# A change to a kernel

A Trainium2 kernel in raw Bass. Each change is traced through the code before it is run; then its result is given, and at the end why.

## The inputs

From the reference program:

~~~python
kernel_name = 'mk_early_fusion_d2_tok_img256_r4_ecc6dc'
~~~

The reference program's inputs, by name, type and shape:

~~~text
x: float32 [8, 1, 1024, 64]
txt: float32 [8, 32, 64]
L0_tok_d_gamma_batched: float32 [1024, 1024]
L0_tok_Wq: float32 [64, 64]
L0_tok_bq: float32 [64]
L0_tok_Wk: float32 [64, 64]
L0_tok_bk: float32 [64]
L0_tok_Wv: float32 [64, 64]
L0_tok_bv: float32 [64]
L0_tok_Wo: float32 [64, 64]
L0_tok_bo: float32 [64]
L0_tok_prelu_a: float32 []
L0_attn_qkv_w: float32 [64, 192]
L0_attn_qkv_b: float32 [192]
L0_attn_proj_w: float32 [64, 64]
L0_attn_proj_b: float32 [64]
L0_attn_rpb_table: float32 [127, 8]
L0_ffn_gate_w: float32 [64, 16]
L0_ffn_gate_b: float32 [16]
L0_ffn_w1: float32 [16, 64, 128]
L0_ffn_b1: float32 [16, 128]
L0_ffn_w2: float32 [16, 128, 64]
L0_ffn_b2: float32 [16, 64]
L0_ffn_gamma: float32 [64]
L0_ffn_beta: float32 [64]
L1_attn_Wq: float32 [64, 64]
L1_attn_Wkv: float32 [128, 64]
L1_attn_Wproj: float32 [64, 64]
L1_attn_bproj: float32 [64]
L1_ffn_ln1_w: float32 [64]
L1_ffn_ln2_w: float32 [64]
L1_ffn_wq: float32 [64, 64]
L1_ffn_wk: float32 [32, 64]
L1_ffn_wv: float32 [32, 64]
L1_ffn_wo: float32 [64, 64]
L1_ffn_router_w: float32 [8, 64]
L1_ffn_w1: float32 [8, 170, 64]
L1_ffn_w2: float32 [8, 64, 170]
L1_ffn_w3: float32 [8, 170, 64]
~~~

## The kernel

This version passes the check below. Parts that the changes do not touch are left out, as marked.

~~~python
from contextlib import ExitStack
import numpy as np
import concourse.bass as bass
from concourse import mybir
F32 = mybir.dt.float32
BF16 = mybir.dt.bfloat16
U32 = mybir.dt.uint32
ALU = mybir.AluOpType
ACT = mybir.ActivationFunctionType
AX = mybir.AxisListType
P = 128
B = 8
TX = 1024
TT = 32
N = TX + TT
C = 64
NT = 9
FULL = 8
NPAD = NT * P
BANK = 512
TH = N // 3
# ... lines 22 to 24 left out
class Names:
    def __init__(self, nc, ctx, const, stage):
        self.nc, self.ctx, self.const, self.stage = nc, ctx, const, stage
        self.side = ("left", "right")[const["building"] % 2]
# ... lines 29 to 37 left out
def enter(eng, const, who):
# ... lines 39 to 48 left out
    if who == "pe":
        left = const["psum_left"].get(no - 1)
        if left is not None:
            left(eng)
# ... lines 53 to 57 left out
def tidy(pool, const):
# ... lines 59 to 66 left out
    for n in numbers:
        if runs and runs[-1].stop == n:
            runs[-1] = range(runs[-1].start, n + 1)
        else:
            runs.append(range(n, n + 1))
# ... lines 72 to 74 left out
def ahead(sp, const):
    no = const["no"]
    fetch = const["fetch"].pop(no + 1, None)
    if fetch is None:
# ... lines 79 to 86 left out
def first_loads(sp, const):
    fetch = const["fetch"].pop(const["no"], None)
    if fetch is not None:
        fetch(sp)
def early(eng, const, who, slot):
    no = const["no"]
    parts = const["early"].get((no + 1, who), {})
    if slot in parts:
# ... lines 95 to 100 left out
        parts.pop(slot)(eng)
def not_early(eng, const, who):
    for _, part in sorted(const["early"].pop((const["no"], who), {}).items(), key=lambda x: x[0]):
        part(eng)
# ... lines 105 to 116 left out
def at_least(eng, sem, value):
    if not isinstance(value, int) or value > 0:
        eng.wait_ge(sem, value)
def by_two(eng, step):
    step(0, 0, True, False)
    for it in range(0, (B - 2) // 2):
# ... lines 123 to 126 left out
    for it in range(0, (B - 2) // 2):
# ... lines 128 to 133 left out
def token_mix(nc, a, const, ps, h_out):
# ... lines 135 to 139 left out
    with ExitStack() as ctx:
# ... lines 141 to 212 left out
        def _(pe):
# ... lines 214 to 232 left out
            def values(b, par):
                pe.wait_ge(S["k_made"], b + 1)
                for m in range(nt // 2):
                    for r in range(2):
                        mm = pe.matmul(ps[:, SIDE + r, m * C:(m + 1) * C], xT[half(r), m * P:(m + 1) * P],
                                       wf[half(r), V0:V0 + C], start=True, stop=True)
                mm.then_inc(S["v_mm"], 1)
# ... lines 240 to 245 left out
            def scores(b, i, last):
                if i == nt:
                    if last:
                        return
                    b, i = b + 1, 0
                par, n = b % 2, b * nt + i
                if i == 0:
                    pe.wait_ge(S["q_made"], b + 1)
                    pe.wait_ge(S["k_made"], b + 1)
                at_least(pe, S["g_made"], n - 1)
                for r in range(2):
                    mm = pe.matmul(ps[:, 2 * (n % 2) + r, :], k[half(r), par, i % 2, (i // 2) * P:(i // 2 + 1) * P],
                                   q[half(r), par, :], start=True, stop=True)
                mm.then_inc(S["s_mm"], 1)
# ... lines 260 to 269 left out
            def step(b, par, first, last):
                for i in range(nt):
                    scores(b, i + 1, last)
                    if not last:
                        if i == place["k"]:
                            keys(b + 1, 1 - par)
                        if i == place["v"]:
                            values(b + 1, 1 - par)
                    weigh(b, i)
                    if not last:
                        if i == place["x_turn"]:
                            x_turn(b + 1, 1 - par)
                        if i == place["q"]:
                            queries(b + 1, 1 - par)
                    if not first and i == place["y_turn"]:
                        y_turn(b - 1, 1 - par)
# ... lines 286 to 306 left out
            values(0, 0)
# ... lines 308 to 311 left out
            scores(0, 0, False)
# ... lines 313 to 338 left out
            def step(b, par, first, last):
                if not first:
                    end(b - 1, 1 - par)
                if not last:
                    x_turned(b + 1)
                if not first:
                    end_rows(b - 1, 1 - par)
                if not last:
                    projected(b + 1, 1 - par)
# ... lines 348 to 364 left out
        def _(dve):
            enter(dve, const, "dve")
            def values(b, par):
                dve.wait_ge(S["v_mm"], b + 1)
                at_least(dve, S["pv_mm"], (b - 1) * nt)
                dve.tensor_tensor(v[:, par, :, :].rearrange("p (m r) c -> p r m c", r=2),
                                  ps[:, SIDE:SIDE + 2, 0:nt // 2 * C].rearrange("p r (m c) -> p r m c", c=C),
                                  bv[:, :].unsqueeze(1).unsqueeze(1).broadcast_to([P, 2, nt // 2, C]), ALU.add)\
                    .then_inc(S["v_made"], 1)
# ... lines 374 to 379 left out
            def step(b, par, first, last):
                for i in range(nt):
                    n = b * nt + i
                    dve.wait_ge(S["s_mm"], n + 1)
                    at_least(dve, S["pv_mm"], n - 1)
                    dve.tensor_tensor(g[:, 2 * (n % 2):2 * (n % 2) + 2, :], ps[:, 2 * (n % 2):2 * (n % 2) + 2, :],
                                      gamT[:, i, :].rearrange("p (r n) -> p r n", r=2), ALU.mult).then_inc(S["g_made"], 1)
                    if not first and i == place["activate"]:
                        activate(b - 1, 1 - par)
                if not last:
                    values(b + 1, 1 - par)
# ... lines 391 to 399 left out
            values(0, 0)
# ... lines 401 to 453 left out
        def parts(x, m, slot0, n, step=1):
# ... lines 455 to 727 left out
            def step(b, par):
                for m in range(NB):
                    if b > 0 and m < 4:
                        copy_queries(b - 1, m)
                    if b > 0 and m == 4:
                        copy_last(b - 1, 1 - par)
                    difference(b, par, m)
                if b == 0:
                    measure(dve, 2, 0)
                if b + 2 < B:
                    norm(dve, b + 2, par)
                for m in range(NB):
                    low(b, m)
                if b + 3 < B:
                    measure(dve, b + 3, 1 - par)
                if b in (4, 5, 6):
                    early(dve, const, "dve", b - 3)
# ... lines 745 to 753 left out
def attend_causal(nc, a, const, ps, qt_d, kt_d, v_d, vt_d, o_d):
    stage = "cau"
    U = 4
    PPB = kt_d.shape[1]
    pairs = B * PPB
# ... lines 759 to 762 left out
    RING, MRING, QT = 4, 3, 3
    groups = []
    for t in range(3):
        q0 = t * TH
        part = [(i, max(0, i * P - q0) if i >= 2 else 0) for i in range(FULL) if i * P < q0 + TH]
        groups += [(t, part[n:n + 2]) for n in range(0, len(part), 2)]
        if TX < q0 + TH:
            groups.append((t, [(None, max(0, TX - q0))]))
    NG, NU = len(groups), sum(len(g) for _, g in groups)
    first_unit = [sum(len(g) for _, g in groups[:n]) for n in range(NG)]
    group_of = [n for n, (_, g) in enumerate(groups) for _ in g]
    third_last = [max(n for n, (t, _) in enumerate(groups) if t == x) for x in range(3)]
# ... lines 775 to 781 left out
    side = ([("max", 1, m) for m in range(AHEAD, NM)] + [("max", 2, m) for m in range(BETWEEN)]
            + [("turn", 1, w) for w in range(QT)] + [("max", 2, m) for m in range(BETWEEN, AHEAD)])
    assert len(side) % MRING == 0
    cut = [len(side) * c // NU for c in range(NU + 1)]
    with ExitStack() as ctx:
# ... lines 787 to 799 left out
        (set_up, mpart_set, ms_set, mask_set, s_mm, p_made, pv_mm, o_cp, mx_mm, mx_red, m_row, m_hi, m_r1, m_mid, c_made,
         t_mm, t_cp) = nm.sems(
            "set_up", "mpart_set", "ms_set", "mask_set", "s_mm", "p_made", "pv_mm", "o_cp", "mx_mm", "mx_red", "m_row", "m_hi",
            "m_r1", "m_mid", "c_made", "t_mm", "t_cp")
# ... lines 804 to 806 left out
        IT = pairs // U
# ... lines 808 to 812 left out
        def body(eng, step):
            for it in range(0, IT - 1):
                step(it, False)
            step(IT - 1, True)
# ... lines 817 to 835 left out
        def _(sp):
# ... lines 837 to 840 left out
            for it in range(1, IT):
                for u in range(U):
                    sp.wait_ge(pv_mm, (it * U + u + 1 - U) * NG)
# ... lines 844 to 846 left out
        def _(pool):
# ... lines 848 to 856 left out
            def step(it):
                for u in range(U):
                    pool.wait_ge(o_cp, (it * U + u + 1) * 3)
                    for g in range(4):
                        s, par = g // 2, g % 2
                        bi, pp = pair_of(it, u)
                        r = (2 * pp + s) * DV
                        dst = o_d[bi, par, r:r + DV, :].rearrange("b p n -> (b p) n")
                        pool.dma_start(dst, o[32 * g:32 * g + DV, u % 2, :]).then_inc(stored[u % 2], 16)
# ... lines 866 to 868 left out
        def _(pe):
# ... lines 870 to 872 left out
            def ring_free(pos, k, last):
                kind, ahead, n = side[pos - MRING]
                pair = k + ahead - (pos < MRING)
                if kind == "turn":
                    pe.wait_ge(t_cp, pair * QT + n + 1)
                elif last:
                    pe.wait_ge(mx_red, min(pair * NM + n + 1, pairs * NM))
                else:
                    pe.wait_ge(mx_red, pair * NM + n + 1)
            def max_scores(m, u, slot):
# ... lines 883 to 885 left out
                if s is not None:
# ... lines 887 to 899 left out
            def turn(w, slot):
                bank = ps[:, 4 + slot, :].bitcast(BF16)
                if w == QT - 1:
# ... lines 903 to 907 left out
            def side_step(it, u, pos, last):
# ... lines 909 to 917 left out
                if kind == "max":
                    max_scores(n, slot, pos % MRING)
                else:
                    turn(n, pos % MRING)
            pe.wait_ge(loads[0], NL)
            for m in range(AHEAD):
                if m >= MRING:
                    pe.wait_ge(mx_red, m - MRING + 1)
                max_scores(m, 0, m % MRING)
            for pos in range(len(side)):
                side_step(-1, U - 1, pos, False)
            def scores(it, u, g, last):
                t, parts = groups[g]
                for c, (i, off) in enumerate(parts):
# ... lines 932 to 935 left out
                    tile = FULL if i is None else i
# ... lines 937 to 939 left out
                    for s in range(2):
                        at, r0 = (bank, TT * s) if i is None else (bank + s, 0)
# ... lines 942 to 949 left out
            def values(it, u, g):
                t, parts = groups[g]
                n0 = u * NU + first_unit[g]
                if g == 0 or third_last[t - 1] == g - 1:
                    pe.wait_ge(o_cp, (it * U + u) * 3 + t)
                of_third = [x for tt, part in groups if tt == t for x, _ in part]
                for c, (i, off) in enumerate(parts):
                    pe.wait_ge(p_made, it * U * NU + n0 + c + 1)
                    r = (n0 + c) % RING
                    for s in range(2):
                        cg = 2 * s + (0 if i is None else i % 2)
                        mine = [x for x in of_third if (0 if x is None else x % 2) == cg % 2]
                        if i is None:
                            mm = pe.matmul(ps[32 * cg:32 * cg + 32, 7, off:TH], vt[:, u, s, :], p[0:2 * TT, r, 0, off:TH],
                                           start=mine[0] == i, stop=mine[-1] == i)
                        else:
                            mm = pe.matmul(ps[32 * cg:32 * cg + 32, 7, off:TH], v[:, u, i, s, :], p[:, r, s, off:TH],
                                           start=mine[0] == i, stop=mine[-1] == i)
                mm.then_inc(pv_mm, 1)
            def step(it, last):
                for u in range(U):
                    for g in range(NG):
                        if u == 0 and g == 0:
                            pe.wait_ge(t_cp, (it * U + 1) * QT)
                            scores(it, 0, 0, last)
                        if g + 1 < NG:
                            scores(it, u, g + 1, last)
                        elif u + 1 < U:
                            pe.wait_ge(t_cp, (it * U + u + 2) * QT)
                            scores(it, u + 1, 0, last)
                        values(it, u, g)
            body(pe, step)
        @block.scalar
        def _(act):
            enter(act, const, "act")
            def turned(k, u, w):
                bank = ps[:, 4 + side.index(("turn", 1, w)) % MRING, :].bitcast(BF16)
                act.wait_ge(t_mm, k * QT + w + 1)
                if w == QT - 1:
# ... lines 989 to 992 left out
                cp.then_inc(t_cp, 1)
            def step(it, last):
                def out_third(u, t):
                    act.wait_ge(pv_mm, (it * U + u) * NG + third_last[t] + 1)
                    if t == 0:
                        act.wait_ge(stored[u % 2], (it * (U // 2) + u // 2) * 64)
                    act.activation(o[:, u % 2, t * TH:(t + 1) * TH], ps[:, 7, 0:TH], ACT.Identity).then_inc(o_cp, 1)
                pending = None
                for u in range(U):
                    for g, (t, parts) in enumerate(groups):
                        for c, (i, off) in enumerate(parts):
                            n = u * NU + first_unit[g] + c
                            act.wait_ge(s_mm, it * U * NU + n + 1)
                            if n >= RING:
                                old = n - RING
                                act.wait_ge(pv_mm, it * U * NG + (old // NU) * NG + group_of[old % NU] + 1)
                            else:
                                act.wait_ge(pv_mm, it * U * NG)
                            bank = 2 * (n % 2)
                            if i is None:
# ... lines 1013 to 1016 left out
                            if not (last and u == U - 1):
                                for w in range(QT):
                                    if cut[n % NU] <= side.index(("turn", 1, w)) < cut[n % NU + 1]:
                                        turned(it * U + u + 1, (u + 1) % U, w)
                        if pending is not None:
                            out_third(*pending)
                            pending = None
                        if g == third_last[t]:
                            pending = (u, t)
                out_third(*pending)
            for w in range(QT):
                turned(0, 0, w)
            body(act, step)
        @block.vector
        def _(dve):
# ... lines 1032 to 1034 left out
            dve.wait_ge(ms_set, 1)
            dve.wait_ge(mpart_set, 1)
            def make(k, u):
                for m, (s, j, i, k0, w) in enumerate(maxes):
                    place = (m - AHEAD if m >= AHEAD else side.index(("max", 2, m))) % MRING
                    dve.wait_ge(mx_mm, k * NM + m + 1)
                    if s is None:
                        red = dve.tensor_reduce(mpart[0:2 * TT, j, 0, i:i + 1], ps[0:2 * TT, 4 + place, 0:w], AX.X, ALU.max)
                    else:
                        red = dve.tensor_reduce(mpart[:, j, s, i:i + 1], ps[:, 4 + place, 0:w], AX.X, ALU.max)
                    red.then_inc(mx_red, 1)
                dve.wait_ge(mx_red, (k + 1) * NM)
                dve.tensor_reduce(mrow[:, :, :], mpart[:, :, :, :], AX.X, ALU.max).then_inc(m_row, 1)
                dve.wait_ge(m_row, k + 1)
                at_least(dve, t_mm, k * QT)
                dve.tensor_scalar(ms_rows(RM), mrow[:, :, :], -1.0, None, ALU.mult).then_inc(m_hi, 1)
                dve.wait_ge(m_hi, k + 1)
                dve.scalar_tensor_tensor(mrest[:, :, :], mrow[:, :, :], -1.0, ms_rows(RM), ALU.mult, ALU.subtract)\
                    .then_inc(m_r1, 1)
                dve.wait_ge(m_r1, k + 1)
                dve.tensor_copy(ms_rows(RM + 1), mrest[:, :, :]).then_inc(m_mid, 1)
                dve.wait_ge(m_mid, k + 1)
                dve.tensor_tensor(ms_rows(RM + 2), mrest[:, :, :], ms_rows(RM + 1), ALU.subtract).then_inc(c_made, 1)
            def step(it, last):
                for u in range(U - 1 if last else U):
                    make(it * U + u + 1, (u + 1) % U)
            make(0, 0)
            body(dve, step)
        yield ready
def attend_heads(nc, a, const, ps, qt_d, kt_d, v_d, vt_d, o_d, corner):
    stage = "att"
    U, PPB = 4, 4
    pairs = B * PPB
# ... lines 1068 to 1080 stand in the diff
    NM = len(maxes)
    AHEAD, BETWEEN = 9, 3
    side = ([("max", 1, m) for m in range(AHEAD, NM)] + [("max", 2, m) for m in range(BETWEEN)]
            + [("turn", 1, w) for w in range(QT)] + [("max", 2, m) for m in range(BETWEEN, AHEAD)])
    assert len(side) % MRING == 0
    place = [(m - AHEAD if m >= AHEAD else side.index(("max", 2, m))) % MRING for m in range(NM)]
    sides = (2, 1, 2, 1, 1, 2, 1, 1, 2) * 2 + (2, 1, 1, 3, 1, 1, 1, 1, 2)
    cut = [sum(sides[:c]) for c in range(NU + 1)]
    assert cut[NU] == len(side) and side[cut[9] - 1][2] == 21 and side[cut[18] - 1][2] == 34
    with ExitStack() as ctx:
        nm = Names(nc, ctx, const, stage)
        qT = nm.sb("qT", [P, U, N], BF16)
        mz = nm.sb("mz", [P, 2, NT, P], BF16)
        kT = nm.sb("kT", [P, U, N], BF16)
        kz = nm.sb("kz", [P, U, 2 * TT], BF16)
        qz = nm.sb("qz", [P, U, 2 * TT], BF16)
        v = nm.sb("v", [P, U, NT, 2, DV])
        vt = nm.sb("vt", [P, U, 2, DV])
        p = nm.sb("p", [P, PRING, 2, TH])
        o = nm.sb("o", [P, 2, N])
        mpart = nm.sb("mpart", [P, NT, 2, 3])
        mrow = nm.sb("mrow", [P, NT, 2])
        mrest = nm.sb("mrest", [P, NT, 2])
        t126 = nm.sb("t126", [P, 8])
        cor = nm.sb("cor", [P, 8, 3, 160], BF16)
        craw = nm.sb("craw", [P, 160, 8])
        cdel = nm.sb("cdel", [P, 3, 160 * 8])
        (set_up, blank, mz_set, mrow_set, t_in, cor_rest, cor_hi, s_mm, p_made, pv_mm, o_cp, mx_mm, mx_red, m_row, m_hi, m_r1, m_mid,
         c_made, t_mm, t_cp) = nm.sems(
            "set_up", "blank", "mz_set", "mrow_set", "t_in", "cor_rest", "cor_hi", "s_mm", "p_made", "pv_mm", "o_cp", "mx_mm", "mx_red", "m_row",
            "m_hi", "m_r1", "m_mid", "c_made", "t_mm", "t_cp")
        stored = nm.pool_dma(const, 2)
        loads = nm.sems("load0", "load1", "load2", "load3")
# ... lines 1114 to 1117 left out
        def body(eng, step):
            for it in range(0, IT - 1):
                step(it, False)
            step(IT - 1, True)
# ... lines 1122 to 1146 left out
        def corner_part(x):
            def part(dve):
# ... lines 1149 to 1151 left out
                    dve.tensor_tensor(cdel[:, 0, :].rearrange("p (m h) -> p m h", h=8), craw[:, :, :],
                                      t126[:, :].unsqueeze(1).broadcast_to([P, 160, 8]), ALU.subtract).then_inc(cor_rest, 1)
                else:
                    dve.wait_ge(cor_hi, x)
                    dve.tensor_tensor(cdel[:, x, :].rearrange("p (m h) -> p h m", h=8),
                                      cdel[:, x - 1, :].rearrange("p (m h) -> p h m", h=8), cor[:, :, x - 1, :],
                                      ALU.subtract).then_inc(cor_rest, 1)
                dve.wait_ge(cor_rest, x + 1)
                dve.tensor_copy(cor[:, :, x, :], cdel[:, x, :].rearrange("p (m h) -> p h m", h=8)).then_inc(cor_hi, 1)
            return part
        const["early"][const["building"], "dve"] = {x + 1: corner_part(x) for x in range(3)}
        yield fetch
        @block.sync
        def _(sp):
            enter(sp, const, "sp")
            first_loads(sp, const)
            sp.wait_ge(set_up, 2)
            for u in range(U):
                if u >= 2:
                    load(sp, 0, u)
                load_last(sp, 0, u)
            for it in range(1, IT):
                for u in range(U):
                    sp.wait_ge(pv_mm, (it * U + u + 1 - U) * NG)
                    load(sp, it, u)
                    load_last(sp, it, u)
            ahead(sp, const)
        @block.gpsimd
        def _(pool):
            enter(pool, const, "pool")
            pool.memset(kz[:, :, :], 0.0).then_inc(set_up, 1)
            pool.memset(qz[:, :, :], 0.0).then_inc(set_up, 1)
            pool.memset(mz[:, :, :, :], 0.0).then_inc(mz_set, 1)
# ... lines 1185 to 1192 stand in the diff
                    pool.wait_ge(o_cp, (it * U + u + 1) * 3)
                    for g in range(4):
                        s, par = g // 2, g % 2
                        r = (2 * u + s) * DV
                        dst = o_d[bass.ds(it, 1), par, r:r + DV, :].rearrange("b p n -> (b p) n")
                        pool.dma_start(dst, o[32 * g:32 * g + DV, u % 2, :]).then_inc(stored[u % 2], 16)
            for it in range(0, IT):
                step(it)
        @block.tensor
        def _(pe):
            enter(pe, const, "pe")
            pe.wait_ge(cor_hi, 3)
            eye = const["eye16"]
            def ring_free(pos, k, last):
                kind, ahead, n = side[pos - MRING]
                pair = k + ahead - (pos < MRING)
                if kind == "turn":
                    pe.wait_ge(t_cp, pair * QT + n + 1)
                elif last:
                    pe.wait_ge(mx_red, min(pair * NM + n + 1, pairs * NM))
                else:
                    pe.wait_ge(mx_red, pair * NM + n + 1)
                apart(pe, const)
            def max_scores(m, u):
                kind, s, j, c = maxes[m]
                bank = 4 + place[m]
                if kind == "full":
                    near = j == 0 and c == 1
                    mm = pe.matmul(ps[:, bank, :], qT[half(s), u, j * P:(j + 1) * P], kT[half(s), u, c * BANK:(c + 1) * BANK],
                                   start=True, stop=not near)
                    if near:
                        for x in range(3):
                            mm = pe.matmul(ps[:, bank, 384:512], eye[:, :], cor[:, 2 * u + s, x, 0:P], start=False, stop=x == 2)
                elif kind == "keys":
# ... lines 1227 to 1235 left out
            def turn(w, u, pos):
                u = u % 2
                bank = ps[:, 4 + pos % MRING, :].bitcast(BF16)
# ... lines 1239 to 1261 left out
                    pe.wait_ge(mx_red, m)
                max_scores(m, 0)
            for pos in range(len(side)):
                side_step(-1, U - 1, pos, False)
            def scores(it, u, g, last):
                t, parts = groups[g]
                cols = slice(t * TH, (t + 1) * TH)
                for c, (_, i) in enumerate(parts):
                    unit = first_unit[g] + c
                    n = (it * U + u) * NU + unit
                    if i is None:
                        for pos in range(cut[unit], cut[unit + 1]):
                            side_step(it, u, pos, last)
                    at_least(pe, p_made, n - 1)
                    apart(pe, const)
                    bank = 2 * (n % 2)
                    near = t == 0 and i in (FULL - 1, None)
                    if i is None:
                        mm = pe.matmul(ps[0:2 * TT, bank, 0:TH], kz[:, u, :], qT[:, u, cols], start=True, stop=not near)
                    else:
                        for s in range(2):
                            mm = pe.matmul(ps[:, bank + s, 0:TH], kT[half(s), u, i * P:(i + 1) * P], qT[half(s), u, cols],
                                           start=True, stop=not near)
                    if near:
                        for s in range(2):
                            for x in range(3):
                                out = ps[s * TT:(s + 1) * TT, bank, 0:P] if i is None else ps[:, bank + s, 0:P]
                                w = cor[:, 2 * u + s, x, P:160] if i is None else cor[:, 2 * u + s, x, 0:P]
                                mm = pe.matmul(out, w, eye[:, :], start=False, stop=x == 2)
                    mm.then_inc(s_mm, 1)
                    if i is not None:
                        for pos in range(cut[unit], cut[unit + 1]):
                            side_step(it, u, pos, last)
# ... lines 1295 to 1307 stand in the diff
                                           stop=True)
                        else:
                            cg = 2 * s + i % 2
                            mm = pe.matmul(ps[32 * cg:32 * cg + DV, 7, 0:TH], v[:, u, i, s, :], p[:, r, s, :], start=i < 2,
                                           stop=i == FULL - 1)
                mm.then_inc(pv_mm, 1)
            def step(it, last):
                for u in range(U):
                    for g in range(NG):
                        if u == 0 and g == 0:
                            pe.wait_ge(t_cp, (it * U + 1) * QT)
                            scores(it, 0, 0, last)
                        if g + 1 < NG:
                            scores(it, u, g + 1, last)
                        elif u + 1 < U:
                            pe.wait_ge(t_cp, (it * U + u + 2) * QT)
                            scores(it, u + 1, 0, last)
                        values(it, u, g)
            body(pe, step)
        @block.scalar
        def _(act):
            enter(act, const, "act")
            def out_third(it, u, t):
                act.wait_ge(pv_mm, (it * U + u) * NG + third_last[t] + 1)
                if t == 0:
                    at_least(act, stored[u % 2], (it * (U // 2) + u // 2) * 64)
                act.activation(o[:, u % 2, t * TH:(t + 1) * TH], ps[:, 7, 0:TH], ACT.Identity).then_inc(o_cp, 1)
            def step(it, pending):
                for u in range(U):
                    for g, (t, parts) in enumerate(groups):
                        for c, (_, i) in enumerate(parts):
                            n = (it * U + u) * NU + first_unit[g] + c
                            act.wait_ge(s_mm, n + 1)
                            old = n - PRING
                            if old >= 0:
                                act.wait_ge(pv_mm, (old // NU) * NG + group_of[old % NU] + 1)
                            bank = 2 * (n % 2)
                            if i is None:
                                e = act.activation(p[0:2 * TT, n % PRING, 0, :], ps[0:2 * TT, bank, 0:TH], ACT.Exp)
# ... lines 1347 to 1362 stand in the diff
            not_early(dve, const, "dve")
            dve.wait_ge(mrow_set, 1)
            dve.wait_ge(mz_set, 1)
            def turned(k):
                u = k % U
                for w in range(QT):
                    bank = ps[:, 4 + side.index(("turn", 1, w)) % MRING, :].bitcast(BF16)
                    dve.wait_ge(t_mm, k * QT + w + 1)
                    if w == 0:
                        add = dve.tensor_tensor(qT[:, u, 0:TX], qT[:, u, 0:TX], bank[:, :], ALU.add)
                    else:
                        for s in range(2):
                            add = dve.tensor_tensor(qT[half(s), u, TX:N], qT[half(s), u, TX:N],
                                                    bank[half(s), s * TT:(s + 1) * TT], ALU.add)
                    add.then_inc(t_cp, 1)
            def make(k):
                def ms_rows(x):
                    return mz[:, k % 2, :, :].rearrange("p t (s r) -> p t s r", r=C)[:, :, :, x]
                for m, (kind, s, j, c) in enumerate(maxes):
                    if m == BETWEEN and k > 0:
                        turned(k - 1)
                    dve.wait_ge(mx_mm, k * NM + m + 1)
                    bank = 4 + place[m]
                    if kind == "full":
                        red = dve.tensor_reduce(mpart[:, j, s, c:c + 1], ps[:, bank, :], AX.X, ALU.max)
                    elif kind == "keys":
                        red = dve.tensor_reduce(mpart[:, 0:FULL, s, 2],
                                                ps[:, bank, 0:FULL * TT].rearrange("p (t n) -> p t n", n=TT), AX.X, ALU.max)
                    else:
                        red = dve.tensor_reduce(mpart[0:2 * TT, FULL, 0, c:c + 1], ps[0:2 * TT, bank, 0:TH], AX.X, ALU.max)
                    red.then_inc(mx_red, 1)
                dve.wait_ge(mx_red, (k + 1) * NM)
                dve.tensor_reduce(mrow[:, 0:FULL, :], mpart[:, 0:FULL, :, :], AX.X, ALU.max).then_inc(m_row, 1)
# ... lines 1396 to 1406 left out
            def step(it, last):
                for u in range(U - 1 if last else U):
                    make(it * U + u + 1)
            make(0)
            body(dve, step)
            turned(IT * U - 1)
        yield ready
def project(nc, a, const, ps, stage, heads, D, o_d, w_in_d, bias_d, res_d, h_out, least=None):
# ... lines 1415 to 1418 left out
    with ExitStack() as ctx:
# ... lines 1420 to 1427 left out
        bias = nm.sb("bias", [P, C]) if bias_d is not None else None
# ... lines 1429 to 1461 left out
        def fetch(sp):
# ... lines 1463 to 1465 left out
            if bias_d is not None:
# ... lines 1467 to 1493 left out
        def _(pool):
# ... lines 1495 to 1512 left out
            if bias_d is not None:
                pool.wait_ge(S["w_in"], 48)
            for b in range(B):
                if NO == 2 and b + 1 < B:
                    add_parts(b + 1, (b + 1) % 2)
                if bias_d is not None:
# ... lines 1519 to 1521 left out
        def _(pe):
# ... lines 1523 to 1554 left out
            pe.wait_ge(S["w_in"], 16 * (2 if bias_d is None else 3))
# ... lines 1556 to 1577 left out
        def _(dve):
            enter(dve, const, "dve")
            def front(b, par):
# ... lines 1581 to 1585 left out
                if least is not None:
# ... lines 1587 to 1590 left out
                for i, (t0, t1) in enumerate(SPAN):
                    if least is not None:
# ... lines 1593 to 1600 left out
            def back(b, par):
                if bias_d is not None:
# ... lines 1603 to 1629 left out
def moe(nc, a, const, ps, stage, relu, E, h_in, outer, h_out, gate_w, gate_b, norm_w, w1_d, b1_d, w3_d, w2_d, b2_d,
# ... lines 1631 to 1636 left out
    U = 2
    RING = 2
# ... lines 1639 to 1647 left out
    with ExitStack() as ctx:
# ... lines 1649 to 1699 left out
        names = ("blank", "w_in", "gate_in", "vec_in", "rows_in", "e_in", "iota_set", "sel_made",
                 "b2_hi", "b2_rest", "st_made", "agg_made", "var_made", "half_set", "rstd_made", "cen_made", "xn_made",
                 "t_mm", "t_cp", "lg_mm", "lg_made", "max_made", "gap_made",
# ... lines 1703 to 1718 left out
        def beside(k, par, first, last, n, end_parts, route_parts):
            for name, part in end_parts:
                if place[name] == n and not first:
                    part(k - 1, 1 - par)
            for name, part in route_parts:
                if place[name] == n and not last:
                    part(k + 1, 1 - par)
# ... lines 1726 to 1790 left out
        def first_stats(dve):
            for _, part in norm_parts[:-1]:
                part(dve, 0, 0)
        const["early"][const["building"], "dve"] = {1: first_stats, 2: lambda dve: norm(dve, 0, 0)}
        def left(pe):
            pe.wait_ge(S["add_made"], MK)
        const["psum_left"][const["building"]] = left
        yield fetch
        @block.sync
        def _(sp):
            enter(sp, const, "sp")
            first_loads(sp, const)
            sp.wait_ge(S["blank"], 3 if relu else 2)
# ... lines 1804 to 1825 left out
            def step(k, par, first, last):
                if not last and not (isinstance(k, int) and k == MK - 2):
                    sp.wait_ge(S["xn_made"], k + 1)
                    load(sp, k + 2, par)
                if k == MK - 1:
                    ahead(sp, const)
                end_rows(k)
                if not first:
                    store(k - 1)
# ... lines 1835 to 1839 left out
        def _(pool):
            enter(pool, const, "pool")
            pool.memset(gw[:, :, :], 0.0).then_inc(S["blank"], 1)
            if relu:
                pool.memset(b2[:, 0, :, :], 0.0).then_inc(S["blank"], 1)
            pool.memset(stk[:, :, :], 0.0).then_inc(S["blank"], 1)
# ... lines 1846 to 1848 left out
            pool.wait_ge(S["blank"], 3 if relu else 2)
# ... lines 1850 to 1871 left out
            def step(k, par, first, last):
                for n in range(NH):
                    beside(k, par, first, last, n, end_parts, route_parts)
                    if last and n == 7:
                        early(pool, const, "pool", 1)
# ... lines 1877 to 1883 left out
            for _, part in end_parts:
                part(MK - 1, (MK - 1) % 2)
# ... lines 1886 to 1888 left out
        def _(pe):
# ... lines 1890 to 1898 left out
            def logits(j, par):
                pe.wait_ge(S["t_cp"], j + 1)
# ... lines 1901 to 1930 left out
            def up1(at):
                k, par, n = at
                if n == 0:
                    pe.wait_ge(S["t_cp"], k + 1)
# ... lines 1935 to 1970 left out
            def step(k, par, first, last):
                for n in range(NH):
                    two, one = over(k, par, n + 2, last), over(k, par, n + 1, last)
                    if two:
                        up1(two)
                    if one:
                        spread(one)
                        if not relu:
                            up3(one)
                    down(k, par, n)
                    beside(k, par, first, last, n, end_parts, route_parts)
            pe.wait_ge(S["gate_in"], 16 * 4)
            for _, part in route_parts:
                part(0, 0)
# ... lines 1985 to 1997 left out
        def _(act):
            enter(act, const, "act")
            def turned(j, par):
                act.wait_ge(S["t_mm"], j + 1)
                act.activation(x1[:, par, :], ps[:, SIDE, 0:EN], ACT.Identity).then_inc(S["t_cp"], 1)
# ... lines 2003 to 2014 left out
            def step(k, par, first, last):
                for n in range(NH):
                    m, r = hr(n), (par * NH + n) % RING
                    act.wait_ge(S["z_mm"], k * NH + n + 1)
                    at_least(act, S["g_made" if relu else "sw_made"], k * NH + n - RING + 1)
                    if relu:
                        zb = 2 * r
                        act.activation(act1[0:m, r, :, :], ps[0:m, zb:zb + 2, 0:EN], ACT.Relu, bias=b1[0:m, n:n + 1])\
                            .then_inc(S["act_made"], 1)
                    else:
                        act.activation(act1[0:m, r, :, :], ps[0:m, 0:2, 0:EN], ACT.Silu).then_inc(S["act_made"], 1)
                    beside(k, par, first, last, n, end_parts, route_parts)
            for _, part in route_parts:
                part(0, 0)
            act.wait_ge(S["rows_in"], NROWS)
            steps(act, step)
            for _, part in end_parts:
                part(MK - 1, (MK - 1) % 2)
        @block.vector
        def _(dve):
# ... lines 2035 to 2136 left out
            route_parts = (*((name, lambda j, par, part=part: part(dve, j, par)) for name, part in norm_parts),
# ... lines 2138 to 2161 left out
            dve.wait_ge(S["blank"], 3 if relu else 2)
            for name, part in route_parts[len(norm_parts):]:
                part(0, 0)
# ... lines 2165 to 2175 left out
            for _, part in end_parts:
                part(MK - 1, (MK - 1) % 2)
        yield ready
def expert_units(nc, a, const, ps, stage, h_in, outer, h_out, gate_w, norm_w, w1_d, w3_d, w2_d, sel_d):
# ... lines 2180 to 2198 left out
    with ExitStack() as ctx:
# ... lines 2200 to 2239 left out
        names = ("blank", "w_in", "gate_in", "vec_in", "rows_in", "e_in", "iota_set", "half_set", "sel_made",
# ... lines 2241 to 2255 left out
        def side_parts(step, parts):
            for name, part in parts:
                j = at(step, place[name])
                if j is not None:
                    part(j)
# ... lines 2261 to 2288 left out
        def _(sp):
            enter(sp, const, "sp")
            first_loads(sp, const)
            sp.wait_ge(S["blank"], 2)
# ... lines 2293 to 2315 left out
        def _(pool):
            enter(pool, const, "pool")
            pool.memset(gw[:, :, :], 0.0).then_inc(S["blank"], 1)
            pool.memset(stk[:, :, :], 0.0).then_inc(S["blank"], 1)
# ... lines 2320 to 2357 left out
        def _(pe):
# ... lines 2359 to 2423 left out
            for step in range(FIRST, LAST):
# ... lines 2425 to 2438 left out
                for e in range(E):
                    j = at(step, gate_step[e])
                    if j is not None:
# ... lines 2442 to 2475 left out
        def _(dve):
# ... lines 2477 to 2549 left out
            for n in range(FIRST, LAST):
                if n == -13:
                    dve.wait_ge(S["iota_set"], 1)
                    dve.wait_ge(S["blank"], 2)
# ... lines 2554 to 2560 left out
                for e in range(E):
                    j = at(n, gate_step[e] + 1)
                    if j is not None:
# ... lines 2564 to 2566 left out
def linear_attn(nc, a, const, ps, h_in, o_d):
    H, D = 8, 8
    DV = D + 1
    with ExitStack() as ctx:
# ... lines 2571 to 2591 left out
        names = ("w_in", "zeroed", "ones_set", "st_made", "agg_made", "var_made", "half_set", "rstd_made",
                 "xn_made", "xt_mm", "xt_cp", "kv_mm", "q_mm", "kneg_made", "qneg_made", "kexp_made", "qexp_made",
                 "kf_made", "qf_made", "va_made", "cx_mm", "cb_made", "o_mm", "o_cp")
# ... lines 2595 to 2654 left out
            def step(b, par, more):
                if more:
                    sp.wait_ge(S["xn_made"], (b + 1) * NT)
                    load(sp, b + 2, par)
# ... lines 2659 to 2661 left out
        def _(pool):
# ... lines 2663 to 2665 left out
            for b in range(0, B):
                if b + 1 < B:
                    root(pool, b + 1)
                pool.wait_ge(S["o_cp"], b * 3 + 3)
                pool.dma_start(o_d[bass.ds(b, 1), 0].rearrange("b r n -> (b r) n"), o[:, :]).then_inc(S["stored"], 16)
        @block.tensor
        def _(pe):
# ... lines 2673 to 2683 left out
            def step(b, par, first, last):
# ... lines 2685 to 2692 left out
                at_least(pe, S["o_cp"], b * 3)
# ... lines 2694 to 2713 left out
        def _(act):
# ... lines 2715 to 2722 left out
            def step(b, par, first, last):
                at_least(act, S["cx_mm"], b)
                for c, (t0, t1) in enumerate(TILES):
                    n = rows(t0)
                    act.wait_ge(S["kneg_made"], b * 3 + c + 1)
                    act.activation(va[0:n, t0:t1, 0:C],
                                   ps[0:n, 3 + c, 0:(t1 - t0) * P].rearrange("p (t c) -> p t c", c=P)[:, :, C:P],
                                   ACT.Identity).then_inc(S["va_made"], 1)
                    act.activation(kexp[0:n, t0:t1, :], kneg[0:n, t0:t1, :], ACT.Exp).then_inc(S["kexp_made"], 1)
                for j in range(3):
                    act.wait_ge(S["qneg_made"], b * 3 + j + 1)
                    act.activation(qexp[:, j * TH:(j + 1) * TH], qneg[:, j * TH:(j + 1) * TH], ACT.Exp).then_inc(S["qexp_made"], 1)
                if not last:
                    copy_turned(b + 1)
                at_least(act, S["stored"], b * 16)
                for j in range(3):
                    act.wait_ge(S["o_mm"], b * 3 + j + 1)
                    act.activation(o[:, j * TH:(j + 1) * TH], ps[0:H * DV, j, 0:TH], ACT.Identity).then_inc(S["o_cp"], 1)
# ... lines 2741 to 2778 left out
def causal_prep(nc, a, const, ps, h_in, u_d, qt_d, kt_d, v_d, vt_d):
    HQ, HK, D = 4, 2, 16
    HR = HQ + HK
    with ExitStack() as ctx:
# ... lines 2783 to 2833 left out
        def slots(x, slot0, n, step=1):
# ... lines 2835 to 2896 left out
            def step(b, par):
                bi = bass.ds(b, 1)
                if b == B - 1:
                    ahead(sp, const)
                if b + 4 < B:
                    sp.wait_ge(S["cen_made"], b + 3)
                    load(sp, b + 4, par)
                for e in ("dve", "act"):
                    sp.wait_ge(S[f"{e}_cp"], (b + 1) * len(by_engine[e]))
                sp.dma_start(qt_d[bi].rearrange("b u w p n -> p (b u w) n"), qT[:, par, :, :]).then_inc(qk_out[par], 16)
                sp.dma_start(kt_d[bi].rearrange("b u p n -> p (b u) n"), kT[:, par, :, :]).then_inc(qk_out[par], 16)
# ... lines 2908 to 2924 left out
            def step(b, par):
                bi = bass.ds(b, 1)
                if b + 2 < B:
                    store_rows(b + 2, par)
                pool.wait_ge(S["vt_made"], b * 4 + 4)
                pool.wait_ge(S["v_made"], b * 6 + 6)
                for k in range(HK):
                    pool.dma_start(v_d[bi, k].rearrange("b p (t s d) -> (b p) t s d", s=2, d=32), v[:, k, :, :, :])\
                        .then_inc(S["v_out"], 16)
                pool.dma_start(vt_d[bi].rearrange("b p n -> (b p) n"), vt[:, :, :, :].rearrange("p k s d -> p (k s d)"))\
                    .then_inc(S["v_out"], 16)
# ... lines 2936 to 2940 left out
        def _(pe):
# ... lines 2942 to 2966 left out
            def stacks_turn(b):
                pe.wait_ge(S["low_made"], b * 2 + 2)
                for c, (kind, i, _) in enumerate(TURNS):
# ... lines 2970 to 2973 left out
                    if kind is not None:
# ... lines 2975 to 2992 left out
        def _(act):
# ... lines 2994 to 3000 left out
            def values(b, c):
                t0, t1 = TILES[c]
                act.wait_ge(S["st_rope"], b * 3 + c + 1)
                act.wait_ge(S["tu_rope"], b * 6 + 2 * c + 2)
                got = ps[:, QKV + c, 0:(t1 - t0) * P].rearrange("p (t c) -> p t c", c=P)
                for k in range(HK):
                    act.activation(v[:, k, t0:t1, :, 0:D],
                                   got[:, :, 96 + k * D:96 + (k + 1) * D].unsqueeze(2).broadcast_to([P, t1 - t0, 2, D]),
                                   ACT.Identity).then_inc(S["v_made"], 1)
# ... lines 3010 to 3024 left out
            def step(b, par, first, last):
# ... lines 3026 to 3031 left out
                values(b, 0)
                if not first:
                    copy_stacks(b - 1, 1 - par, mine[2:3])
                values(b, 1)
                if not first:
                    copy_stacks(b - 1, 1 - par, mine[3:])
                values(b, 2)
# ... lines 3039 to 3074 left out
        def _(dve):
# ... lines 3076 to 3112 left out
            def copy_stacks(b, par, turns):
                for c in turns:
# ... lines 3115 to 3118 left out
                    if kind is not None:
# ... lines 3120 to 3222 left out
def program(nc, a, out):
    with ExitStack() as ctx:
# ... lines 3225 to 3266 left out
        def build(no):
# ... lines 3268 to 3270 left out
            if const["fetch"][no] is None:
# ... lines 3272 to 3300 left out
~~~

## The check

Each version is built for the chip and then run in the instruction-level simulator with its race detector on. The run must end, and the outputs must be finite and agree with the reference within bounds. A version can fail by a data race, a semaphore race, a deadlock, NaN or inf, wrong values, a read of memory that it has not written, or a refusal by the build. The simulator fills memory that was never written with NaN and refuses most reads of bytes that still belong to an earlier tile.

## Change 1, to the kernel above

~~~diff
--- before.py
+++ after.py
@@ -1068,13 +1068,13 @@
     IT = pairs // U
     D = 8
     DV = D + 1
-    QT, MRING, PRING = 2, 3, 9
+    QT, MRING, PRING = 2, 3, 18
     units = [(t, i) for t in range(3) for i in (*range(FULL), None)]
-    groups = [(t, [(t, i) for i in part]) for t in range(3) for part in ((0, 1, 2, 3), (4, 5, 6, 7, None))]
+    groups = [(t, [(t, i) for i in part]) for t in range(3) for part in ((*range(FULL), None),)]
     NU, NG = len(units), len(groups)
     first_unit = [sum(len(g) for _, g in groups[:n]) for n in range(NG)]
     group_of = [n for n, (_, g) in enumerate(groups) for _ in g]
-    third_last = [2 * t + 1 for t in range(3)]
+    third_last = list(range(3))
     maxes = [("full", s, j, c) for j in range(FULL) for c in range(2) for s in range(2)]
     maxes.insert(21, ("query", 0, 0, 0))
     maxes += [("query", 0, 0, c) for c in range(1, 3)] + [("keys", s, 0, 0) for s in range(2)]
@@ -1185,8 +1185,9 @@
             pool.wait_ge(mz_set, 1)
             pool.memset(vt[2 * TT:P, :, :, :], 0.0).then_inc(blank, 1)
             pool.wait_ge(blank, 1)
-            pool.memset(p[2 * TT:P, PRING - 1, :, :], 0.0).then_inc(blank, 1)
-            pool.wait_ge(blank, 2)
+            for i in range(2):
+                pool.memset(p[2 * TT:P, NT * i + FULL, :, :], 0.0).then_inc(blank, 1)
+                pool.wait_ge(blank, 2 + i)
             tidy(pool, const)
             def step(it):
                 for u in range(U):
@@ -1295,13 +1296,12 @@
             def values(it, u, g):
                 t, parts = groups[g]
                 n0 = (it * U + u) * NU + first_unit[g]
-                if g % 2 == 0:
-                    at_least(pe, o_cp, (it * U + u) * 3 + t)
+                at_least(pe, o_cp, (it * U + u) * 3 + t)
                 for c, (_, i) in enumerate(parts):
                     pe.wait_ge(p_made, n0 + c + 1)
                     r = (n0 + c) % PRING
                     if i is None:
-                        pe.wait_ge(blank, 2)
+                        pe.wait_ge(blank, 3)
                     for s in range(2):
                         if i is None:
                             mm = pe.matmul(ps[64 * s:64 * s + DV, 7, 0:TH], vt[:, u, s, :], p[:, r, 0, :], start=False,
@@ -1347,16 +1347,14 @@
                             else:
                                 e = act.activation(p[:, n % PRING, :, :], ps[:, bank:bank + 2, 0:TH], ACT.Exp)
                             e.then_inc(p_made, 1)
-                            if pending is not None and g % 2 == 1:
-                                out_third(*pending)
-                                pending = None
-                        if g == third_last[t]:
-                            pending = (it, u, t)
-                return pending
-            pending = None
+                            if c == 0 and len(pending) == 2:
+                                out_third(*pending.pop(0))
+                        pending.append((it, u, t))
+            pending = []
             for it in range(IT):
-                pending = step(it, pending)
-            out_third(*pending)
+                step(it, pending)
+            for left in pending:
+                out_third(*left)
         @block.vector
         def _(dve):
             enter(dve, const, "dve")
~~~

### Trace

1. The hunks in order.
 - Hunk 1: `PRING` goes 9 to 18, so SBUF tile `p` becomes [128, 18, 2, 352]. `groups` goes from six half-thirds to three whole thirds. `third_last` goes from [1, 3, 5] to [0, 1, 2].
 - Hunk 2: Pool zeroes `p[64:128, 8]` and `p[64:128, 17]`; `blank` ends at 3, not 2.
 - Hunk 3: PE `values` always waits `o_cp`, and waits `blank` at 3. Bank 7 is involved.
 - Hunk 4: Act keeps a list of pending thirds; `out_third` runs two groups late. It touches `pv_mm`, `o_cp`, `stored`, `o` and bank 7.

2. Derived numbers. `units` has 27 entries, so `NU` = 27 and `NG` = 3. `first_unit` = [0, 9, 18], and `group_of` is nine each of 0, 1 and 2. With 32 pairs, `pv_mm` ends at 96 and `o_cp` at 96. Does any printed user still assume six groups? SP waits `(it * U + u + 1 - U) * NG`, and Act waits `(it * U + u) * NG + third_last[t] + 1` and `(old // NU) * NG + group_of[old % NU] + 1`. All are derived. For pair 1, third 2, Act's value is 3 + 2 + 1 = 6, which is exactly the sixth `values` call. `sides` and `cut` are indexed by unit and `NU` is still 27, so the assert on `cut` holds as before.

3. Blank rows. The `None` units are n = 9j + 8, because 27 is a multiple of 9. So n % 18 is 8 when j is even and 17 when j is odd. Pool's `NT * i + FULL` gives 9·0 + 8 = 8 and 9·1 + 8 = 17. Could an ordinary unit overwrite those zero rows? Ordinary units have n % 9 in 0..7, so their slots are 0..7 and 9..16. The `None` activation writes only `p[0:2 * TT, ...]`, disjoint from partitions 64..127. The zeros therefore survive all 32 pairs.

4. Semaphore `blank`. The `vt` memset makes 1, and Pool waits 1. Memset i = 0 makes 2, and Pool waits 2; memset i = 1 makes 3, and Pool waits 3. PE waits 3 before its first full-height read of `p[:, r, 0, :]` at unit 8. The Trainium skill warns that consecutive Pool instructions are no barrier between its cores; each memset here is followed by its own wait, and the value 3 implies all three. Memset into SBUF at partition 64 is the same form as the old one.

5. Ring reuse. Units 0..17 have `old` < 0 and fill fresh slots. Unit 18 reuses slot 0 with `old` = 0, so it waits `pv_mm` ≥ 1. Unit 27 (pair 1, first) has `old` = 9, group 1, so it waits ≥ 2. Unit 45 has `old` = 27, so it waits 3 + 0 + 1 = 4. Each wait names the completion of the whole group that read the slot. PE reads `r = (n0 + c) % PRING` with global `n0`, matching Act's `n % PRING`. PE matmuls complete in program order, so the increment on the group's last matmul covers the rest.

6. Can PE and Act lock up? PE issues scores(0), scores(1), values(0), scores(2), values(1), scores(3), values(2), with groups numbered globally. Act at unit 18 needs values(0), which precedes scores(2). values(0) needs `p_made` 1..9 and `o_cp` ≥ 0: free. Scores for unit n need `p_made` ≥ n - 1, which trails by two units and so never needs a later `values` call than those already issued.

7. Pending list. Group 0 ends with one entry, group 1 with two. At group 2, c = 0, `out_third` takes third 0 after unit 18's activation, and in general group G flushes third G - 2. It waits `pv_mm` ≥ G - 1, satisfied by values(G - 2), which PE issues before scores(G). PE's values(1) waits `o_cp` ≥ 1, supplied in Act's group 2 right after unit 18; scores(2) already precedes values(1). Values(2) waits ≥ 2, supplied in group 3 after unit 27. No cycle in the early or middle trips.

8. The tail. In group 95 Act flushes third 93, making `o_cp` 94. Values(94) waits ≥ 94 and runs after scores(95). After the loops `pending` holds 94 and 95. The first waits `pv_mm` ≥ 95 and makes `o_cp` 95; values(95) waits 95, then the last third is copied, giving 96. Pool's last wait is 32·3 = 96. The tail closes.

9. Bank 7. Values(G) with `start=i < 2` overwrites the bank only after `o_cp` ≥ G, meaning thirds 0..G - 1 were copied. Formerly the wait stood on the first half of each third; now each group is a whole third, so the unconditional wait falls at the same place. The accumulation order 0..7, None inside a third is the same, with the `None` product added to column groups 0 and 2, which i = 0 opened. Act's read waits for the third's final matmul. No PE write meets an Act read there.

10. Tile `o`. For t = 0, `out_third` waits `stored[u % 2]` ≥ (2·it + u // 2)·64. For pair 5 (it 1, u 1) that is 128: pairs 1 and 3, four DMAs of 16 each. Pair 3's stores need `o_cp` ≥ 12, met because Act copied its three thirds earlier in its own order. Later copying only delays the stores.

11. Lookahead. Scores of pair k + 1's first third, nine units rather than four, now precede the last `values` of pair k. Do their side steps need data held up by that? In units 0..8 the thirteen side steps are ("max", 1, 9..21), for pair k + 2, whose loads wait on pair k - 2 being finished. Pair k - 2's last `values` was issued before scores for pair k - 1's second third. The distance-2 entries start at position 28, beyond `cut[18]`, after more `values` calls. `t_cp` for pair k + 1 depends on pair k's side work and DVE, neither of which waits on `pv_mm` in the printed lines. The exact load waits in `side_step` are left out.

12. Space. If `p` is four bytes per element, it grows from 25344 to 50688 bytes per partition. The printed tiles of this stage then sum to about 113 KB of roughly 208 KiB. The neighbouring stage's and constant tiles are left out, so the total cannot be formed. This is the remaining doubt.

13. Python. `step` mutates the list passed as `pending`, and tuples (it, u, t) match `out_third(it, u, t)`. The dropped return is no longer used.

14. Weighing: the riskiest new access is Act's rewrite of a `p` slot eighteen units on, closed by the `pv_mm` wait built from `old`; next is PE's read of slot 17's zero rows, closed by `blank` at 3. No fault was found in the printed lines; only the unseen space total could stop the build. The forecast is a pass.

Verdict before the run: it passes the check (chance of passing: 83 in 100).

### Result

The version deadlocked.

~~~text
DeadlockException: Deadlock detected!
simulate(): machine quiescent with 17 timeline(s) still parked — deadlock:
  core 0 I-16003: parked on SemWait { wait: SyncWait { sync_type: semaphore, id: 180, ant_name: Some("att_s_mm"), wait_mode: sem_ge_imm, wait_value: Some(109), wait_reg: None }, receive_overhead_ns: 4 }
  core 0 I-18953: parked on SemWait { wait: SyncWait { sync_type: semaphore, id: 184, ant_name: Some("att_mx_mm"), wait_mode: sem_ge_imm, wait_value: Some(195), wait_reg: None }, receive_overhead_ns: 7 }
  core 0 I-3795: parked on SemWait { wait: SyncWait { sync_type: semaphore, id: 182, ant_name: Some("att_pv_mm"), wait_mode: sem_ge_imm, wait_value: Some(12), wait_reg: None }, receive_overhead_ns: 0 }
[cut]
~~~

## Trying a fix

Act is parked at `att_s_mm` ≥ 109, which is n = 108: pair 4, unit 0, the first unit of it = 1. The wait for `att_pv_mm` ≥ 12 fits SP at it = 1, u = 3, and `att_mx_mm` ≥ 195 is DVE's 5·37 + 9 + 1; both are downstream. PE issues scores one group ahead only inside one `step`: at u = 3, g = 2 neither branch runs, so values(11) precedes scores(12). Values(11) waits `o_cp` ≥ 11, hence the copy of third 10. Hunk 4 delays that copy until after unit 108's activation, which needs scores(12). That closes the cycle. The same gap recurs at every trip boundary. A repair can copy the older pending third before Act waits for the next trip. Doing it at the end of Act's `step` leaves PE's order and its side steps alone.

~~~diff
--- before.py
+++ after.py
@@ -1351,4 +1351,5 @@
                                 out_third(*pending.pop(0))
                         pending.append((it, u, t))
+                out_third(*pending.pop(0))
             pending = []
             for it in range(IT):
~~~

Third 10 now needs only values(10), so `o_cp` reaches 11 and values(11) runs before scores(12). One third stays pending; group 12 makes it two, and group 13 copies third 11, which values(12) awaits after scores(13). The last trip leaves one third for the final loop, so `o_cp` still ends at 96. The popped third has t = 1 and adds no `stored` wait. The build got through, so space is settled; a race later in the run, or in left-out lines, remains possible. Chance of passing: 90 in 100.

The patched version passed the check.

The run confirms that the cycle is gone at all seven trip boundaries; the patched version was not run on a chip. The patch cures the fault. It gives up part of the deferral: once in each trip but the last, a pair's t = 1 third is copied one group after its own instead of two. In the last trip the order of Act's copies is unchanged. PE's `step`, where `elif u + 1 < U` stops the lookahead, is another place where a repair could be made.

## Why change 1 failed

The rule comes from the code: a wait that stands in a queue ahead of the work its count depends on can never be met. The Trainium skill's page on debugging hangs names unsatisfiable semaphore waits as a cause, so a chip would hang too (not run).

The old `step` was safe: third 10 was copied during the second half of third 11, whose scores preceded the wait.

The trace in hindsight. Step 7 is the deciding false one: "No cycle in the early or middle trips." It tried groups 0 to 3 only, where u = 0 hands over to u = 1, and took `scores(G)` before `values(G - 1)` as general. Step 6 had numbered groups globally from that same first pair. Step 8 then went straight to the tail, groups 94 and 95; no step ran the hand-over from it = 0, u = 3 to it = 1, although `elif u + 1 < U` and `if u == 0 and g == 0` print it.

Step 11 repeats the error: scores of pair k + 1's first third do not precede the last `values` of pair k when k % 4 = 3. Step 9 is right that the wait stands at "the same place", before a third's first product; what moved is Act's copy, from the second half of the next third to the first unit of the third after that. The patched version moves it earlier again only for the older third pending at the end of a trip. The ring, `blank` and unit numbers recount correctly.

To carry over. When a copy is deferred by more groups and the producer waits on its count, run the queue order at every loop boundary where the lookahead stops, here u = U - 1, not only at the first trips and the tail.
